# A change to a kernel

A Trainium2 kernel in raw Bass. Each change is traced through the code before it is run; then its result is given, and at the end why.

## The inputs

From the reference program:

~~~python
kernel_name = 'mk_early_fusion_d1_tok_img512_r4_da2184'
~~~

The reference program's inputs, by name, type and shape:

~~~text
x: float32 [16, 3, 224, 224]
txt: float32 [16, 128, 128]
L0_tok_W: float32 [128, 2352]
L0_tok_b: float32 [128]
L0_tok_class_token: float32 [1, 128]
L0_tok_pos_embed: float32 [65, 128]
L0_attn_Wqk: float32 [128, 256]
L0_attn_bqk: float32 [256]
L0_attn_lepe_w: float32 [128, 1, 3]
L0_attn_lepe_b: float32 [128]
L0_ffn_gate_w: float32 [8, 128]
L0_ffn_biases: float32 [8]
L0_ffn_w1: float32 [8, 128, 256]
L0_ffn_w3: float32 [8, 128, 256]
L0_ffn_w2: float32 [8, 256, 128]
L0_ffn_sw1: float32 [128, 256]
L0_ffn_sw3: float32 [128, 256]
L0_ffn_sw2: float32 [256, 128]
~~~

## The kernel

This version passes the check below. Parts that the changes do not touch are left out, as marked.

~~~python
import numpy as np
import concourse.bass as bass
from concourse import mybir
from contextlib import ExitStack
F32 = mybir.dt.float32
F32R = mybir.dt.float32r
BF16 = mybir.dt.bfloat16
I32 = mybir.dt.int32
U32 = mybir.dt.uint32
ALU = mybir.AluOpType
ACT = mybir.ActivationFunctionType
AX = mybir.AxisListType
P = 128
B, CH, IMG, GRID = 16, 3, 224, 8
PATCH = IMG // GRID
IN_D = CH * PATCH * PATCH
KB = IN_D // P
KR = IN_D - KB * P
D = 128
NP_, NT = GRID * GRID, 128
SEQ = 1 + NP_ + NT
NTOK = B * SEQ
H, HD = 8, 16
G = B // 2
LN_EPS, Z_EPS = 1e-5, 1e-6
E, HID = 8, 256
J = 3 * G + 1
CLS = J - 1
NID = J * P
CAP = 3328
TILES = (2 * NTOK - E) // P + E
ROW = D + 1
BIG = 1 << 20
U = 8
SLOTS = 2
FIRST = [(0, 4), (4, 9), (9, 14), (14, KB)]
FIRST_AT = {a: i for i, (a, _) in enumerate(FIRST)}
assert TILES % U == 0 and U % SLOTS == 0 and CAP >= NTOK + P and CAP % 256 == 0
C_ID, C_TRI, C_MASK = 0, P, 2 * P
C_COS = 3 * P
C_SIN = C_COS + 2 * HD
C_CHOICE = C_SIN + 2 * HD
C_RANK = C_CHOICE + E
C_BASE = C_RANK + E
C_ONES = C_BASE + E
C_IOTA = C_ONES + E
C_HALF = C_IOTA + TILES
C_SPLIT = C_HALF + 6
C_VALID = C_SPLIT + 4
C_BUF = C_VALID + 1
NCONST = C_BUF + U
# ... lines 52 to 80 left out
def build(nc, patches, txt, w_tok, cls, pos, wqk, bqk, small, gate_b,
          w1, w3, w2, sw1, sw3, sw2, consts, dests, out):
    xs_dram = nc.dram_tensor("xs_dram", [E * CAP + P, ROW], F32).ap()
    y_dram = nc.dram_tensor("y_dram", [2 * NID, D], F32).ap()
    ctx = ExitStack()
    with ctx:
        def sb(name, shape, dt=F32):
            return ctx.enter_context(nc.sbuf_tensor(name, shape, dt))
        def pb(name):
            return ctx.enter_context(nc.psum_tensor(name, [P, 512], F32))
        def sem(name):
            return ctx.enter_context(nc.semaphore(name))
        def sems(name, n):
            return [sem(f"{name}{i}") for i in range(n)]
# ... lines 95 to 131 left out
        att = sb("att", [P, 5, 3, 2 * D])
# ... lines 133 to 150 left out
        GATE_AT, PLACE_AT, TOTAL_AT = 400, 440, 480
# ... lines 152 to 198 left out
        YC = 6
        CHUNKS = [(a, min(a + YC, J)) for a in range(0, J, YC)]
        first_loaded = sems("first_loaded", len(FIRST))
        s_cst, s_wtok, s_cls, s_pos, s_wqk, s_bq, s_cols, s_ids, s_wexp = (
            sem(n) for n in ("s_cst", "s_wtok", "s_cls", "s_pos", "s_wqk", "s_bq", "s_cols", "s_ids", "s_wexp"))
        x_loaded, txt_loaded = sems("x_loaded", 2), sems("txt_loaded", 3)
        ones_set, turns_set, pad_set, ids_ready = sem("ones_set"), sem("turns_set"), sem("pad_set"), sem("ids_ready")
# ... lines 206 to 208 left out
        C_STAT, C_NM, C_FT, C_KVC = 1, 2, 3, 4
        C_LV, C_RS, C_ROW, C_COL, C_EX, C_SET = 1, 2, 3, 6, 7, 10
        C_ROWT, C_QK, C_QKT, C_KV = 1, 2, 3, 4
# ... lines 212 to 217 left out
        qka_done, qkb_done, exa_done, exb_done, fta_done, ftb_done = (
            sem(n) for n in ("qka_done", "qkb_done", "exa_done", "exb_done", "fta_done", "ftb_done"))
        cs_done, rr_done, ks_done = sem("cs_done"), sem("rr_done"), sem("ks_done")
        qT_done, qrT_done, qc_done, qrc_done = sem("qT_done"), sem("qrT_done"), sem("qc_done"), sem("qrc_done")
        kv_done, kst_done, kvt_done, kvm_done, ksm_done = (
# ... lines 223 to 226 left out
        sr_done, h2_done = sem("sr_done"), sem("h2_done")
# ... lines 228 to 248 left out
        def tiles_of(g):
            return list(range(3 * g, 3 * g + 3)) + ([CLS] if g == G - 1 else [])
        def rows_of(j):
            return B if j == CLS else P
# ... lines 253 to 260 left out
        SH = G + 1
# ... lines 262 to 264 left out
        EARLY = 6
# ... lines 266 to 287 left out
        def _(sp):
# ... lines 289 to 298 left out
            for g in range(1, G):
# ... lines 300 to 308 left out
                if g == 2:
                    sp.dma_start(sw13[:, 0:HID], sw1[:, :]).then_inc(s_wexp, 16)
                    sp.dma_start(sw13[:, HID:2 * HID], sw3[:, :]).then_inc(s_wexp, 16)
                    sp.dma_start(sw2_sb[:], sw2.rearrange("(k q) d -> q k d", q=P)).then_inc(s_wexp, 16)
                    sp.dma_start(w13[:, :, 0:HID], w1.rearrange("e d h -> d e h")).then_inc(s_wexp, 16)
                    sp.dma_start(w13[:, :, HID:2 * HID], w3.rearrange("e d h -> d e h")).then_inc(s_wexp, 16)
                    sp.dma_start(w2_sb[:], w2.rearrange("e (k q) d -> q e k d", q=P)).then_inc(s_wexp, 16)
            def loaded_values(name, ap, n, low, high):
                regs = [sp.alloc_register(f"{name}{i}") for i in range(n)]
# ... lines 318 to 359 left out
        def _(act):
            A = nc.scalar.activation
# ... lines 362 to 372 left out
            def inverse_log(g):
                act.wait_ge(den_done, g + 1)
                A(zl[:], bank[0 if g == G - 1 else 5][:, 0:2 * SEQ], ACT.Ln, bias=Z_EPS).then_inc(zl_done, 1)
            def inverse(g):
                act.wait_ge(zl_done, g + 1)
                after(act, ot_done, g)
                A(zr[:], zl[:], ACT.Exp, scale=-1.0).then_inc(zr_done, 1)
            def columns2(g):
                act.wait_ge(x2_turned, g + 1)
                nc.scalar.copy(x2T[:, 3 * P * g:3 * P * g + 3 * P], bank[6][:, 0:3 * P]).then_inc(x2T_done, 1)
            def columns1(g):
                act.wait_ge(xt_turned, g + 1)
                after(act, hl_done, g - 1)
                nc.scalar.copy(xT[g % 2][:, 2:2 * SEQ], bank[2][:, 0:2 * (SEQ - 1)]).then_inc(xT_done, 1)
            def scores(g):
                act.wait_ge(gate_done, g + 1)
                nc.scalar.copy(sc[:, 3 * g:3 * g + 3, :], bank[6][:, GATE_AT:GATE_AT + 3 * E].rearrange(
                    "p (j e) -> p j e", e=E)).then_inc(sc_done, 1)
            def exps_most(g):
                act.wait_ge(qka_done, g + 1)
                after(act, ftb_done, g)
                A(ex[:, 0:2, :], bank[0][:].rearrange("p (t c) -> p t c", t=2), ACT.Exp, bias=-1.0).then_inc(exa_done, 1)
            def exps_rest(g):
                act.wait_ge(qkb_done, g + 1)
                A(ex[:, 2, :], bank[1][:, 0:2 * D], ACT.Exp, bias=-1.0).then_inc(exb_done, 1)
            def centre_tap(g):
                act.wait_ge(xT_done, g + 1)
                after(act, s_done, g - 1)
                A(hl[g % 2][:], xT[g % 2][:], ACT.Identity, bias=cols[:, 3:4], scale=cols[:, 1:2]).then_inc(lc_done, 1)
            def queries(g):
                act.wait_ge(qT_done, g + 1)
                after(act, num_done, g)
                nc.scalar.copy(qq[:, 0, 1:SEQ, :].rearrange("p t b -> p (t b)"), bank[2][:, 0:2 * (SEQ - 1)]).then_inc(qc_done, 1)
            def turned_queries(g):
                act.wait_ge(qrT_done, g + 1)
                after(act, num_done, g)
                nc.scalar.copy(qq[:, 1, 1:SEQ, :].rearrange("p t b -> p (t b)"), bank[3][:, 0:2 * (SEQ - 1)]).then_inc(qrc_done, 1)
# ... lines 410 to 415 left out
            def rstd_texts(turn, first, end):
# ... lines 417 to 419 left out
                A(texts_of(rs1, first, end), texts_of(lv1, first, end), ACT.Exp, scale=-0.5).then_inc(rsx_done, 1)
            def rstd2(g):
                act.wait_ge(st2_done, g + 1)
                at = slice(3 * g, 3 * g + 3)
                A(lv2[:, at], mv2[:, at, 1], ACT.Ln, bias=LN_EPS).then_inc(lv2_done, 1)
                act.wait_ge(lv2_done, g + 1)
                A(rs2[:, at], lv2[:, at], ACT.Exp, scale=-0.5).then_inc(rs2_done, 1)
            def key_sums(g):
                act.wait_ge(kst_done, g + 1)
                for b in range(2):
                    last = A(ksm[:, b, :], mask, ACT.Copy, scale=kst[:, b:b + 1])
                last.then_inc(ksm_done, 1)
# ... lines 432 to 443 left out
            def by_turns(g):
                act.wait_ge(xrow_done, g + 1)
                after(act, kv_done, g - 1)
                for b in range(2):
                    last = A(xm[g % 2][:, b, :], xrow[g % 2][:, 0, :], ACT.Copy, scale=cst[:, C_HALF + b:C_HALF + b + 1])
                last.then_inc(xm_done, 1)
            def norm2(g):
                act.wait_ge(nm2_done, g + 1)
                for j in range(3 * g, 3 * g + 3):
                    last = A(xd[:, j, :, 0:D], hrow[:, j, :].rearrange("p (o d) -> p o d", o=1).broadcast_to([P, 2, D]),
                             ACT.Identity, bias=nm2[:, j:j + 1], scale=rs2[:, j:j + 1])
                last.then_inc(x2_done, 1)
# ... lines 456 to 461 left out
            act.wait_ge(cls_pe, C_ROWT)
            nc.scalar.copy(xclsT[:], bank[6][:, 0:B]).then_inc(cls_act, 1)
            for i in range(2):
                nc.scalar.copy(xT[i][:, 0:2], bank[6][:, 0:2]).then_inc(cls_act, 1)
            act.wait_ge(cls_pe, C_QK)
            A(ex_c[:], bank[1][0:B, 0:2 * D], ACT.Exp, bias=-1.0).then_inc(cls_act, 1)
            act.wait_ge(s_cols, 32)
            def round_w13(e):
                part = slice(e * 2 * HID, (e + 1) * 2 * HID)
                nc.scalar.copy(w13_h[:, part], w13_flat[:, part]).then_inc(wh_done, 1)
            for i in range(-1, G - 1):
                if i == 0:
                    act.wait_ge(cls_pe, C_QKT)
                    for k in range(2):
                        nc.scalar.copy(qq[:, k, 0, :], bank[6][:, 32:34]).then_inc(cls_act, 1)
                    nc.scalar.copy(kc[:], bank[6][:, 64:65]).then_inc(cls_act, 1)
                if i >= 1:
                    inverse(i - 1)
                if i >= 0:
                    exps_most(i)
                    by_turns(i)
                    exps_rest(i)
                    centre_tap(i)
                if i >= 1:
                    rstd2(i - 1)
                if i + 1 < G:
                    if i < 2:
                        rstd_texts(i + 2, i + 1, G if i == 1 else i + 2)
                    norm_texts(i + 1)
                if i >= 1:
                    norm2(i - 1)
                if i >= 0:
                    queries(i)
                if i >= 1:
                    columns2(i - 1)
                if i + 1 < G:
                    rstd1(i + 1)
                    norm_patches(i + 1)
                if i >= 0:
                    key_sums(i)
                if i >= 1:
                    scores(i - 1)
                if i >= 0:
                    turned_queries(i)
                if i + 1 < G:
                    columns1(i + 1)
                if i >= 0:
                    inverse_log(i)
            def shared_silu(c, m):
                n = shared_cols(c)[1]
                act.wait_ge(sh_up, 2 * c + m + 1)
                after(act, sh_mul, 2 * c - 1 + m)
                A(sh_s[m][:, 0:n], bank[up_banks(c, m)[0]][:, 0:n], ACT.Silu).then_inc(sh_act, 1)
            act.wait_ge(s_wexp, 96)
            act.wait_ge(tok_done, G)
            inverse(G - 2)
            exps_most(G - 1)
            exps_rest(G - 1)
            round_w13(0)
            centre_tap(G - 1)
            by_turns(G - 1)
            queries(G - 1)
            round_w13(1)
            round_w13(2)
            round_w13(3)
            key_sums(G - 1)
            rstd2(G - 2)
            turned_queries(G - 1)
            inverse_log(G - 1)
            inverse(G - 1)
            act.preload_act_table(ACT.Silu)
            norm2(G - 2)
            shared_silu(0, 0)
            act.wait_ge(s_done, G)
            nc.scalar.copy(s_col[:].rearrange("p (g b) -> p g b", b=2), s_all[:, :, 0:2]).then_inc(s_done, 1)
            columns2(G - 2)
            shared_silu(0, 1)
            act.preload_act_table_set("natural_log_exp_and_others")
            scores(G - 2)
            act.wait_ge(st2_done, G + 1)
            last_tiles = [(P, slice(3 * (G - 1), CLS)), (B, slice(CLS, J))]
            for rows, at in last_tiles:
                last = A(lv2[0:rows, at], mv2[0:rows, at, 1], ACT.Ln, bias=LN_EPS)
            last.then_inc(lv2_done, 1)
            act.wait_ge(lv2_done, G)
            for rows, at in last_tiles:
                last = A(rs2[0:rows, at], lv2[0:rows, at], ACT.Exp, scale=-0.5)
            last.then_inc(rs2_done, 1)
            act.preload_act_table(ACT.Silu)
            shared_silu(1, 0)
            shared_silu(1, 1)
            act.wait_ge(nm2_done, G)
            A(xd[:, CLS - 1, 0, 0:D], hrow[:, CLS - 1, :], ACT.Identity, bias=nm2[:, CLS - 1:CLS],
              scale=rs2[:, CLS - 1:CLS]).then_inc(x2_done, 1)
            shared_silu(2, 0)
            act.wait_ge(x2_turned, G)
            nc.scalar.copy(x2T[:, 3 * P * (G - 1):3 * P * (G - 1) + 3 * P + B], bank[6][:, 0:3 * P + B]).then_inc(x2T_done, 1)
            shared_silu(2, 1)
            act.wait_ge(gate_done, G)
            nc.scalar.copy(sc[:, 3 * (G - 1):CLS, :], bank[6][:, GATE_AT:GATE_AT + 3 * E].rearrange("p (j e) -> p j e", e=E))
            nc.scalar.copy(sc[0:B, CLS, :], bank[6][0:B, GATE_AT + 3 * E:GATE_AT + 4 * E]).then_inc(sc_done, 1)
            act.wait_ge(x2_done, G + 1)
            for j in tiles_of(G - 1):
                rows = rows_of(j)
                nc.scalar.copy(xd[0:rows, j, 1, 0:D], xd[0:rows, j, 0, 0:D]).then_inc(twice_done, 1)
            shared_silu(3, 0)
            round_w13(4)
            shared_silu(3, 1)
            round_w13(5)
            shared_silu(4, 0)
            round_w13(6)
            shared_silu(4, 1)
            shared_silu(5, 0)
            round_w13(7)
            shared_silu(5, 1)
            act.wait_ge(top_done, 1)
            A(sg[:], by_slot[:], ACT.Exp, scale=-1.0).then_inc(sg_done, 1)
            act.preload_act_table(ACT.Silu)
            def gate(n, u):
                at, q = slot(u, 0), u % 2
                act.wait_ge(up_done[at], turns(n, u, 0))
                after(act, hm_done[slot(u, 2)], turns(n, u, 2))
                A(hs[q][:], bank[2 + q][:, 0:HID], ACT.Silu).then_inc(silu_done[at], 1)
            def turned(n, u):
                at, q = slot(u, 1), (u - 1) % 2
                act.wait_ge(th_done[at], turns(n, u, 1))
                after(act, dn_done[slot(u, 3)], turns(n, u, 3))
                nc.scalar.copy(hmT[q][:], bank[4 + q][:, 0:HID].rearrange("p (m t) -> p m t", m=2)).then_inc(hmT_done[at], 1)
            def result(n, u):
                at, q, buf = slot(u, 2), u % 2, (u - 2) % U
                act.wait_ge(dn_done[at], turns(n, u, 2))
                after(act, y_sent[buf], 16 * (n - 1 if u < 2 else n))
                nc.scalar.copy(ys[buf][:], bank[6 + q][:, 0:D]).then_inc(ys_done[at], 1)
            def act_step(n, u):
                if exists(n, u, 0):
                    gate(n, u)
                if exists(n, u, 1):
                    turned(n, u)
                if exists(n, u, 2):
                    result(n, u)
            expert_steps(act, act_step, 2)
            def second_results(c):
                a = CHUNKS[c][0]
                act.wait_ge(y_loaded[1][c], 16)
                for j in range(a, weighed_by_act(c)):
                    last = A(y_rows[:, 1, j, :], y_rows[:, 1, j, :], ACT.Copy, scale=weight[:, 1, j:j + 1])
                last.then_inc(scaled, 1)
            act.wait_ge(weight_done, 1)
            shared_silu(EARLY, 0)
            shared_silu(EARLY, 1)
            shared_silu(EARLY + 1, 0)
            second_results(0)
            shared_silu(EARLY + 1, 1)
            shared_silu(EARLY + 2, 0)
            shared_silu(EARLY + 2, 1)
            for c in range(1, len(CHUNKS) - 1):
                second_results(c)
            for c in range(2, len(CHUNKS)):
                act.wait_ge(fin_done, c + 1)
                for dst, src in out_views(c)[1::2]:
# ... lines 622 to 663 left out
        def _(dve):
            V = nc.vector
            steps = [0]
            def then(ins):
                steps[0] += 1
                ins.then_inc(chain, 1)
                dve.wait_ge(chain, steps[0])
# ... lines 671 to 679 left out
            def less_mean(nm, mv, rs, rows, at):
                return V.scalar_tensor_tensor(out=nm[0:rows, at], in0=mv[0:rows, at, 0], scalar=-1.0, in1=rs[0:rows, at],
                                              op0=ALU.mult, op1=ALU.mult)
# ... lines 683 to 698 left out
            def mean2(g):
                dve.wait_ge(rs2_done, g + 1)
                less_mean(nm2, mv2, rs2, P, slice(3 * g, 3 * g + 3)).then_inc(nm2_done, 1)
            def elu_most(g):
                dve.wait_ge(exa_done, g + 1)
                after(dve, ks_done, g)
                V.scalar_tensor_tensor(out=ft[:, 0:2, :], in0=ex[:, 0:2, :], scalar=1.0,
                                       in1=bank[0][:].rearrange("p (t c) -> p t c", t=2),
                                       op0=ALU.min, op1=ALU.max).then_inc(fta_done, 1)
# ... lines 708 to 718 left out
            def turn(g):
                dve.wait_ge(cs_done, g + 1)
                after(dve, kv_done, g)
                after(dve, qrT_done, g)
                V.tensor_tensor(rr[:], cc[:], ss[:], ALU.add).then_inc(rr_done, 1)
            def heads(g):
                dve.wait_ge(kv_done, g + 1)
                after(dve, num_done, g)
                after(dve, ksm_done, g)
                V.tensor_tensor(kst[:], bank[4][:, 2 * D:2 * D + 2], kc[:].broadcast_to([P, 2]), ALU.add).then_inc(kst_done, 1)
                V.tensor_tensor(kvt[:], bank[4][:, 0:2 * D].rearrange("p (b c) -> p b c", b=2),
                                mask.rearrange("p (o c) -> p o c", o=1).broadcast_to([P, 2, D]), ALU.mult).then_inc(kvt_done, 1)
                dve.wait_ge(kvt_done, g + 1)
                V.tensor_tensor(kvm[:], kvt[:], kv_c[:].rearrange("p (o c) -> p o c", o=1).broadcast_to([P, 2, D]),
                                ALU.add).then_inc(kvm_done, 1)
            def tap_before(g):
                x, y, n = xT[g % 2], hl[g % 2], 2 * (SEQ - 1)
                dve.wait_ge(lc_done, g + 1)
                V.scalar_tensor_tensor(out=y[:, 2:2 + n], in0=x[:, 0:n], scalar=cols[:, 0:1], in1=y[:, 2:2 + n],
                                       op0=ALU.mult, op1=ALU.add).then_inc(tap_done, 1)
            def tap_behind(g):
                x, y, n = xT[g % 2], hl[g % 2], 2 * (SEQ - 1)
                dve.wait_ge(tap_done, g + 1)
                V.scalar_tensor_tensor(out=y[:, 0:n], in0=x[:, 2:2 + n], scalar=cols[:, 2:3], in1=y[:, 0:n],
                                       op0=ALU.mult, op1=ALU.add).then_inc(hl_done, 1)
            def attended(g):
                dve.wait_ge(zr_done, g + 1)
                dve.wait_ge(num_done, g + 1)
                V.tensor_tensor(ot[:], bank[4][:, 0:2 * SEQ], zr[:], ALU.mult).then_inc(ot_done, 1)
            def mixed(g):
                dve.wait_ge(ot_done, g + 1)
                dve.wait_ge(hl_done, g + 1)
                V.tensor_tensor(s_all[:, g, :], ot[:], hl[g % 2][:], ALU.add).then_inc(s_done, 1)
            def second_rows(g):
                dve.wait_ge(sr_done, g + 1)
                at = slice(3 * g, 3 * g + 3)
                V.tensor_tensor(hrow[:, at, :], bank[3][:, 0:3 * D].rearrange("p (t d) -> p t d", t=3), hrow[:, at, :],
                                ALU.add).then_inc(h2_done, 1)
            def second_stats(g):
                dve.wait_ge(h2_done, g + 1)
                tile_stats(st2, mv2, [3 * g, 3 * g + 1, 3 * g + 2], bs2, seen2).then_inc(st2_done, 1)
            def raw_best(g):
                for j in tiles_of(g):
                    V.max(raw8[:, j, :], sc[:, j, :]).then_inc(raw_done, 1)
            def choices(g):
                tiles = tiles_of(g)
                a, b, n = 3 * g, (J if g == G - 1 else 3 * g + 3), len(tiles)
                dve.wait_ge(sc_done, g + 1)
                then(V.tensor_tensor(scb[:, a:b, :], sc[:, a:b, :],
                                     gateb_sb[:].rearrange("p (o e) -> p o e", o=1).broadcast_to([P, n, E]), ALU.add))
                for j in tiles:
                    last = V.max(mx8[:, j, :], scb[:, j, :])
                if g < G - 1:
                    raw_best(g)
                then(last)
                for j in tiles:
                    last = V.max_index(ix8[:, j, :], mx8[:, j, :], scb[:, j, :])
                then(last)
                then(V.tensor_tensor(pick[:, a:b], cst[:, C_CHOICE:C_CHOICE + E].rearrange("p (o k e) -> p o k e", o=1, k=1)
                                     .broadcast_to([P, n, 2, E]),
                                     ix8[:, a:b, 0:2].rearrange("p j (k e) -> p j k e", e=1).broadcast_to([P, n, 2, E]),
                                     ALU.is_equal))
                if g == G - 1:
                    then(V.tensor_scalar(pick[:, CLS], pick[:, CLS], cst[:, C_VALID:C_VALID + 1], None, ALU.mult))
                then(V.tensor_tensor(bc[g][:, 1:1 + n, :], pick[:, a:b, 0, :], pick[:, a:b, 1, :], ALU.add))
                after_this = total[:] if g == G - 1 else bc[g + 1][:, 0, :]
                first = 0 if g > 0 else 1
                with nc.allow_low_precision(reason="whole numbers up to 25"):
                    V.tensor_reduce(after_this, bc[g][:, first:1 + n, :].rearrange("p j e -> p e j"), AX.X, ALU.add
                                    ).then_inc(both_done, 1)
            def positions(g):
                a, b = 3 * g, (J if g == G - 1 else 3 * g + 3)
                n = b - a
                dve.wait_ge(place_done, g + 1)
                V.tensor_tensor(prod[:, a:b], pick[:, a:b],
                                bank[6][:, PLACE_AT:PLACE_AT + n * E].rearrange("p (j k e) -> p j k e", k=1, e=E)
                                .broadcast_to([P, n, 2, E]), ALU.mult).then_inc(pr_done, 1)
                dve.wait_ge(pr_done, g + 1)
                V.tensor_reduce(pos_2[:, a:b, :], prod[:, a:b], AX.X, ALU.add).then_inc(slots_done, 1)
                dve.wait_ge(slots_done, g + 1)
                with nc.allow_low_precision(reason="whole numbers below 2 ** 24"):
                    V.tensor_reduce(pos_i[:, a:b, 0], pos_2[:, a:b, :], AX.X, ALU.min)
                    V.tensor_reduce(pos_i[:, a:b, 1], pos_2[:, a:b, :], AX.X, ALU.max).then_inc(pos_done, 1)
# ... lines 802 to 842 left out
            for i in range(G - 1):
                if i >= 1:
                    mean1(i)
                    heads(i - 1)
                    tap_behind(i - 1)
                if i == 1:
                    for g in range(4, G):
# ... lines 850 to 859 left out
                elu_rest(i)
                if i == 0:
                    mean_texts(2, 1, 2)
                if i >= 2:
                    positions(i - 2)
                if i >= 1:
                    mean2(i - 1)
                if i == 1:
                    mean_texts(3, 2, G)
                turn_parts(i)
                if i + 1 < G:
                    patch_rows(i + 1)
                turn(i)
                if i + 1 < G:
                    patch_stats(i + 1)
                tap_before(i)
                if i == 0:
                    text_stats(2)
                    text_stats(3)
            def shared_mul(c, m):
                n = shared_cols(c)[1]
                dve.wait_ge(sh_act, 2 * c + m + 1)
                if m == 0:
                    after(dve, sh_down, c)
                V.tensor_tensor(sh_h[m][:, 0:n], sh_s[m][:, 0:n], bank[up_banks(c, m)[1]][:, 0:n], ALU.mult
                                ).then_inc(sh_mul, 1)
            def shared_add(c):
                dve.wait_ge(sh_down, c + 1)
                if c < G:
                    V.tensor_tensor(hrow[:, 3 * c:3 * c + 3, :], bank[3][:, 0:3 * D].rearrange("p (t d) -> p t d", t=3),
                                    hrow[:, 3 * c:3 * c + 3, :], ALU.add).then_inc(sh_add, 1)
                else:
                    V.tensor_tensor(hrow[0:B, CLS, :], bank[3][0:B, 0:D], hrow[0:B, CLS, :], ALU.add).then_inc(sh_add, 1)
            def remainder_w13(e):
                dve.wait_ge(wh_done, e + 1)
                part = slice(e * 2 * HID, (e + 1) * 2 * HID)
                V.tensor_tensor(w13_l[:, part], w13_flat[:, part], w13_h[:, part], ALU.subtract).then_inc(wl_done, 1)
            def per_tile(ap):
                return ap.rearrange("p (j o) -> p j o", o=1).broadcast_to([P, ap.shape[1], E])
            def every_tile(ap):
                return ap.rearrange("p (o e) -> p o e", o=1).broadcast_to([P, TILES, E])
            iota = cst[:, C_IOTA:C_IOTA + TILES]
            mean1(G - 1)
            heads(G - 2)
            tap_behind(G - 2)
            choices(G - 3)
            attended(G - 2)
            mixed(G - 2)
            elu_most(G - 1)
            elu_rest(G - 1)
            turn_parts(G - 1)
            second_rows(G - 2)
            turn(G - 1)
            tap_before(G - 1)
            second_stats(G - 2)
            heads(G - 1)
            mean2(G - 2)
            positions(G - 3)
            tap_behind(G - 1)
            attended(G - 1)
            mixed(G - 1)
            remainder_w13(0)
            second_rows(G - 1)
            remainder_w13(1)
            second_stats(G - 1)
            shared_mul(0, 0)
            dve.wait_ge(sr_done, G + 1)
            V.tensor_tensor(hrow[0:B, CLS, :], bank[3][0:B, 3 * D:4 * D], hrow[0:B, CLS, :], ALU.add).then_inc(h2_done, 1)
            dve.wait_ge(h2_done, G + 1)
            tile_stats(st2, mv2, [CLS], bs2, seen2).then_inc(st2_done, 1)
            shared_mul(0, 1)
            choices(G - 2)
            dve.wait_ge(rs2_done, G)
            dve.wait_ge(st2_done, G + 1)
            for rows, at in ((P, slice(3 * (G - 1), CLS)), (B, slice(CLS, J))):
                last = less_mean(nm2, mv2, rs2, rows, at)
            last.then_inc(nm2_done, 1)
            dve.wait_ge(nm2_done, G)
            for j in (CLS - 3, CLS - 2, CLS):
                rows = rows_of(j)
                last = V.tensor_scalar(xd[0:rows, j, 0, 0:D], hrow[0:rows, j, :], rs2[0:rows, j:j + 1], nm2[0:rows, j:j + 1],
                                       ALU.mult, ALU.add)
            last.then_inc(x2_done, 1)
            positions(G - 2)
            shared_add(0)
            shared_mul(1, 0)
            shared_mul(1, 1)
            remainder_w13(2)
            remainder_w13(3)
            shared_mul(2, 0)
            shared_add(1)
            shared_mul(2, 1)
            choices(G - 1)
            shared_mul(3, 0)
            positions(G - 1)
            V.tensor_tensor(tab_p[:], bank[6][:, TOTAL_AT:TOTAL_AT + E], cst[:, C_BASE:C_BASE + E], ALU.add).then_inc(ends_done, 1)
            then(V.tensor_scalar(ti[:, 0, :], bank[6][:, TOTAL_AT:TOTAL_AT + E], float(P - 1), None, ALU.add))
            then(V.tensor_scalar(ti[:, 1, :], ti[:, 0, :], 7, None, ALU.arith_shift_right))
            then(V.tensor_copy(tf[:], ti[:, 1, :]))
            shared_add(2)
            V.tensor_scalar(t_w[:], tf[:], float(-P), float(CAP), ALU.mult, ALU.add)
            then(V.tensor_tensor_scan(te[:], cst[:, C_ONES:C_ONES + E], tf[:], 0.0, ALU.mult, ALU.add))
            then(V.tensor_tensor(ge[:], per_tile(iota), every_tile(te[:]), ALU.is_ge))
            shared_mul(3, 1)
            then(V.tensor_tensor(gn[:], ge[:], every_tile(t_w[:]), ALU.mult))
            then(V.tensor_reduce(t_s[:], gn[:], AX.X, ALU.add))
            then(V.scalar_tensor_tensor(out=t_r[:], in0=iota, scalar=float(P), in1=t_s[:], op0=ALU.mult, op1=ALU.add))
            V.tensor_scalar(tab_r[:], t_r[:], float(E * CAP), None, ALU.min).then_inc(tab_done, 1)
            shared_mul(4, 0)
            shared_add(3)
            shared_mul(4, 1)
            then(V.tensor_reduce(t_e[:], ge[:], AX.X, ALU.add))
            dve.wait_ge(tab_done, 1)
            V.tensor_scalar(tab_e[:], t_e[:], float(E - 1), float(2 * D), ALU.min, ALU.mult).then_inc(tab_done, 1)
            shared_add(4)
            for k in range(2):
                last = V.tensor_scalar(t_n[:, k, :], cst[:, C_BUF:C_BUF + U], te[:, E - 2 + k:E - 1 + k], None, ALU.add)
            then(last)
            then(V.tensor_copy(tab_n[:], t_n[:]))
            then(V.tensor_scalar(tab_n[:], tab_n[:], 3, None, ALU.arith_shift_right))
            V.tensor_scalar(tab_n[:], tab_n[:], 4, None, ALU.logical_shift_left).then_inc(tab_done, 1)
            shared_mul(5, 0)
            remainder_w13(4)
            shared_mul(5, 1)
            raw_best(G - 1)
            then(V.tensor_tensor(swap[:], ix8[:, :, 0], ix8[:, :, 1], ALU.is_gt))
            dve.wait_ge(raw_done, J)
            then(V.tensor_scalar(keep[:], swap[:], -1.0, 1.0, ALU.mult, ALU.add))
            best = raw8[:, :, 0:2].rearrange("p j k -> p k j")
            V.tensor_tensor(part[:, 0], best, keep[:].rearrange("p (k j) -> p k j", k=1).broadcast_to([P, 2, J]), ALU.mult)
            then(V.tensor_tensor(part[:, 1], best[:, ::-1, :], swap[:].rearrange("p (k j) -> p k j", k=1)
                                 .broadcast_to([P, 2, J]), ALU.mult))
            V.tensor_tensor(by_slot[:], part[:, 0], part[:, 1], ALU.add).then_inc(top_done, 1)
            for e in range(5, E):
                remainder_w13(e)
            shared_add(5)
            def weights(step):
                if step == 2:
                    dve.wait_ge(sg_done, 1)
                    then(V.tensor_scalar(sg[:], sg[:], 1.0, None, ALU.add))
                if step == 3:
                    then(V.reciprocal(sg[:], sg[:]))
                if step == 4:
                    then(V.tensor_tensor(mx[:], sg[:, 0, :], sg[:, 1, :], ALU.add))
                if step == 5:
                    then(V.reciprocal(mx[:], mx[:]))
                if step == 6:
                    for k in range(2):
                        last = V.tensor_tensor(weight[:, k, :], sg[:, k, :], mx[:], ALU.mult)
                    last.then_inc(weight_done, 1)
            def untransposed(n, u):
                q = u % 2
                dve.wait_ge(tx_done[slot(u, 0)], turns(n, u, 0))
                after(dve, up_done[slot(u, 2)], turns(n, u, 2))
                V.tensor_copy(xsT_h[q][:], bank[q][:, 0:P]).then_inc(xh_done, 1)
                dve.wait_ge(xh_done, U * n + u + 1)
                V.tensor_tensor(xsT_l[q][:], bank[q][:, 0:P], xsT_h[q][:], ALU.subtract
                                ).then_inc(xsT_done[slot(u, 0)], 1)
            def gated(n, u):
                at, q, buf = slot(u, 2), u % 2, (u - 2) % U
                after(dve, y_sent[buf], 16 * (n - 1 if u < 2 else n))
                V.tensor_copy(goal[buf][:], xs[buf][:, D:ROW])
                dve.wait_ge(silu_done[at], turns(n, u, 2))
                after(dve, th_done[slot(u, 4)], turns(n, u, 4))
                V.tensor_tensor(hm[q][:], hs[q][:], bank[2 + q][:, HID:2 * HID], ALU.mult).then_inc(hm_done[at], 1)
            def dve_step(n, u):
                if exists(n, u, 0):
                    untransposed(n, u)
                if exists(n, u, 2):
                    gated(n, u)
                if n == 0:
                    weights(u)
            expert_steps(dve, dve_step, 2)
            def first_results(c):
                a, b = CHUNKS[c]
                rows = rows_of(a)
                dve.wait_ge(y_loaded[0][c], 16)
                for j in range(a, b):
                    last = V.scalar_tensor_tensor(
                        out=hrow[0:rows, j, :], in0=y_rows[0:rows, 0, j, :], scalar=weight[0:rows, 0, j:j + 1],
                        in1=hrow[0:rows, j, :], op0=ALU.mult, op1=ALU.add)
                last.then_inc(fin_first, 1)
# ... lines 1042 to 1057 left out
            first_results(0)
            shared_mul(EARLY, 0)
            shared_mul(EARLY, 1)
            first_results(1)
            shared_mul(EARLY + 1, 0)
            shared_add(EARLY)
            first_results(2)
            all_results(0)
            shared_mul(EARLY + 1, 1)
            dve.wait_ge(sh_add, EARLY + 1)
            first_results(3)
            shared_mul(EARLY + 2, 0)
            dve.wait_ge(fin_first, 4)
            shared_add(EARLY + 1)
            shared_mul(EARLY + 2, 1)
            all_results(1)
            shared_add(EARLY + 2)
            dve.wait_ge(sh_add, EARLY + 3)
            first_results(4)
# ... lines 1077 to 1080 left out
        def _(pe):
            M, T = nc.tensor.matmul, nc.tensor.transpose
# ... lines 1083 to 1111 left out
            def project_rest(g):
                after(pe, ftb_done, g)
                project_tile(bank[1][:, 0:2 * D], text_cols(xT[g % 2], 2 + P, 1)).then_inc(qkb_done, 1)
            def mixed_rows(g):
                pe.wait_ge(s_done, g + 1)
                pe.wait_ge(qrc_done, g + 1)
                T(bank[3][:, 0:P], s_all[:, g, 2:2 + P], ident)
                for b in range(2):
                    last = T(bank[3][:, P * (1 + b):P * (2 + b)], text_cols(s_all[:, g, :], 2 + P, b), ident)
                last.then_inc(sr_done, 1)
            def mixed_cls():
                pe.wait_ge(s_done, G + 1)
                pe.wait_ge(h2_done, G)
                T(bank[3][0:B, 3 * P:4 * P], s_col[:], ident).then_inc(sr_done, 1)
# ... lines 1126 to 1130 left out
            def turn_queries(g):
# ... lines 1132 to 1139 left out
                last.then_inc(ks_done, 1)
            def turn_turned(g):
                after(pe, h2_done, g)
                if g == 0:
                    pe.wait_ge(hp_done, 2)
                feature_rows(bank[3], rr).then_inc(qrT_done, 1)
            def sums(g):
                pe.wait_ge(rr_done, g + 1)
                pe.wait_ge(xm_done, g + 1)
                after(pe, ot_done, g)
# ... lines 1150 to 1154 left out
            def attend(g):
                pe.wait_ge(qc_done, g + 1)
                pe.wait_ge(kvm_done, g + 1)
                pe.wait_ge(ksm_done, g + 1)
                after(pe, zl_done, g)
                den = bank[0 if g == G - 1 else 5]
                for b in range(2):
                    last = M(of_batch(den[:, 0:2 * SEQ], b), ksm[:, b, :], qq[:, 0, :, b], start=True, stop=True)
                last.then_inc(den_done, 1)
                pe.wait_ge(qrc_done, g + 1)
                for b in range(2):
                    last = M(of_batch(bank[4][:, 0:2 * SEQ], b), kvm[:, b, :], qq[:, 1, :, b], start=True, stop=True)
                last.then_inc(num_done, 1)
            def turn_second(g):
                pe.wait_ge(x2_done, g + 2 if g == G - 1 else g + 1)
                after(pe, pr_done, g)
                for t, j in enumerate(tiles_of(g)):
                    rows = rows_of(j)
                    last = T(bank[6][:, P * t:P * t + rows], xd[0:rows, j, 0, 0:D], ident[0:rows, 0:rows])
                last.then_inc(x2_turned, 1)
            def gate(g):
                pe.wait_ge(x2T_done, g + 1)
                for t, j in enumerate(tiles_of(g)):
                    rows = rows_of(j)
                    last = M(bank[6][0:rows, GATE_AT + E * t:GATE_AT + E * t + E], x2T[:, P * j:P * j + rows], gate_sb,
                             start=True, stop=True)
                last.then_inc(gate_done, 1)
            def place(g):
                n = len(tiles_of(g))
                pe.wait_ge(both_done, g + 1)
                ps = bank[6][:, PLACE_AT:PLACE_AT + n * E]
                M(ps, tri_b[:], bc[g][:, 1:1 + n, :], start=True, stop=False)
                M(ps, ones_b[0:1, :], base_b[:, 0:n, :], start=False, stop=False)
                if g > 0:
                    M(ps, ones_b[:], bc[g][:, 0:1, :].broadcast_to([P, n, E]), start=False, stop=False)
                for t in range(n - 1):
                    last = M(bank[6][:, PLACE_AT + (t + 1) * E:PLACE_AT + n * E], ones_b[:],
                             bc[g][:, 1 + t:2 + t, :].broadcast_to([P, n - 1 - t, E]), start=False, stop=(t == n - 2))
                if g == G - 1:
                    last = M(bank[6][:, TOTAL_AT:TOTAL_AT + E], ones_b[:], total[:], start=True, stop=True)
                last.then_inc(place_done, 1)
# ... lines 1196 to 1221 left out
            for i in range(1, G - 1):
# ... lines 1223 to 1225 left out
                if i >= 2:
                    turn_second(i - 2)
                sums(i - 1)
                turn_turned(i - 1)
                if i >= 2:
                    gate(i - 2)
                turn_rows(i)
                attend(i - 1)
# ... lines 1234 to 1236 left out
                mixed_rows(i - 1)
                project_rest(i)
                if i + 1 < G:
                    tokens(i + 1, 1)
                if i >= 2:
                    place(i - 2)
                if i + 1 < G:
                    tokens(i + 1, 2)
            def shared_up(c, m):
                at, n = shared_cols(c)
                first, second = up_banks(c, m)
                after(pe, sh_mul, 2 * c + m - 2)
                if c == 0 and m == 0:
                    pe.wait_ge(hp_done, G)
                    pe.wait_ge(zl_done, G - 1)
                if c == 0 and m == 1:
                    pe.wait_ge(ftb_done, G)
                if c == 1 and m == 0:
                    pe.wait_ge(ot_done, G)
                x = x2T[:, at:at + n]
                M(bank[second][:, 0:n], sw13[:, HID + P * m:HID + P * m + P], x, start=True, stop=True)
                if c == 0 and m == 1:
                    pe.wait_ge(qc_done, G)
                M(bank[first][:, 0:n], sw13[:, P * m:P * m + P], x, start=True, stop=True).then_inc(sh_up, 1)
            def shared_down(c):
                n = shared_cols(c)[1]
                after(pe, sh_add, c)
                if c == 0:
                    pe.wait_ge(h2_done, G + 1)
                pe.wait_ge(sh_mul, 2 * c + 2)
                for t in range(max(n // P, 1)):
                    rows = min(n, P)
                    for m in range(2):
                        last = M(bank[3][0:rows, D * t:D * t + D], sh_h[m][:, P * t:P * t + rows], sw2_sb[:, m, :],
                                 start=(m == 0), stop=(m == 1))
                last.then_inc(sh_down, 1)
            tokens(G - 1, 3)
            turn_queries(G - 2)
            turn_second(G - 3)
            sums(G - 2)
            turn_turned(G - 2)
            gate(G - 3)
            turn_rows(G - 1)
            attend(G - 2)
            project_most(G - 1)
            project_rest(G - 1)
            pe.wait_ge(s_wexp, 96)
            turn_queries(G - 1)
            mixed_rows(G - 2)
            place(G - 3)
            shared_up(0, 0)
            sums(G - 1)
            turn_turned(G - 1)
            attend(G - 1)
            shared_up(0, 1)
            mixed_rows(G - 1)
            shared_up(1, 0)
            turn_second(G - 2)
            mixed_cls()
            gate(G - 2)
            shared_up(1, 1)
            shared_down(0)
            shared_up(2, 0)
            place(G - 2)
            shared_up(2, 1)
            shared_down(1)
            turn_second(G - 1)
            gate(G - 1)
            shared_up(3, 0)
            shared_down(2)
            place(G - 1)
            shared_up(3, 1)
            shared_up(4, 0)
            shared_up(4, 1)
            shared_down(3)
            shared_up(5, 0)
            shared_down(4)
            shared_up(5, 1)
            shared_down(EARLY - 1)
            pe.wait_ge(sh_add, EARLY)
            pe.wait_ge(tab_done, 2)
            at_regs = [[pe.alloc_register(f"at_w2_{k}_{u}") for u in range(U)] for k in range(2)]
            def expert_at(n, u, back):
                t = U * n + u - back
                return pe.snap(at_regs[t // U % 2][t % U], min_val=0, max_val=(E - 1) * 2 * D)
            def transposed(n, u):
                q = u % 2
                if u == 0:
                    pe.reg_load(at_regs[n % 2], tab_e[0:1, U * n:U * n + U])
                pe.wait_ge(xs_loaded[u], 16 * n + 16)
                T(bank[q][:, 0:P], xs[u][:, 0:D], ident).then_inc(tx_done[slot(u, 0)], 1)
            def up(n, u):
                at, q = slot(u, 2), u % 2
                first = expert_at(n, u, 2)
                pe.wait_ge(xsT_done[at], turns(n, u, 2))
                terms = [(xsT_h, w13_h), (xsT_h, w13_l), (xsT_l, w13_h)]
                for i, (x, w) in enumerate(terms):
                    last = M(bank[2 + q][:, 0:2 * HID], x[q][:], w[:, bass.ds(first * 2, 2 * HID)],
                             start=(i == 0), stop=(i == 2))
                last.then_inc(up_done[at], 1)
            def hidden(n, u):
                at, q = slot(u, 3), (u - 1) % 2
                pe.wait_ge(hm_done[at], turns(n, u, 3))
                for m in range(2):
                    last = T(bank[4 + q][:, P * m:P * m + P], hm[q][:, P * m:P * m + P], ident)
                last.then_inc(th_done[at], 1)
            def down(n, u):
                at, q = slot(u, 4), u % 2
                w = w2_sb[:].rearrange("p e k d -> p (e k d)")
                first = expert_at(n, u, 4)
                pe.wait_ge(hmT_done[at], turns(n, u, 4))
                after(pe, ys_done[slot(u, 6)], turns(n, u, 6))
                for m in range(2):
                    last = M(bank[6 + q][:, 0:D], hmT[q][:, m, :], w[:, bass.ds(first + m * D, D)],
                             start=(m == 0), stop=(m == 1))
                last.then_inc(dn_done[at], 1)
            def pe_step(n, u):
                if exists(n, u, 2):
                    up(n, u)
                if exists(n, u, 0):
                    transposed(n, u)
# ... lines 1358 to 1362 left out
            expert_steps(pe, pe_step, 4)
            shared_up(EARLY, 0)
            for k in range(SLOTS):
                pe.wait_ge(ys_done[k], TILES // SLOTS)
            for c in range(EARLY, SH):
                shared_up(c, 1)
                if c + 1 < SH:
                    shared_up(c + 1, 0)
                shared_down(c)
_OUT = (NTOK, D)
def kernel(x, txt, L0_tok_W, L0_tok_b, L0_tok_class_token, L0_tok_pos_embed, L0_attn_Wqk, L0_attn_bqk,
# ... lines 1374 to 1398 left out
    args = [nc.dram_tensor(k, a.shape, mybir.dt.from_np(a.dtype), kind="ExternalInput").ap()
            for k, a in arrays.items()]
    args.append(nc.dram_tensor("out_tokens", _OUT, F32, kind="ExternalOutput").ap())
# ... lines 1402 to 1405 left out
~~~

## The check

Each version is built for the chip and then run in the instruction-level simulator with its race detector on. The run must end, and the outputs must be finite and agree with the reference within bounds. A version can fail by a data race, a semaphore race, a deadlock, NaN or inf, wrong values, a read of memory that it has not written, or a refusal by the build. The simulator fills memory that was never written with NaN and refuses most reads of bytes that still belong to an earlier tile.

## Change 1, to the kernel above

~~~diff
--- before.py
+++ after.py
@@ -505,6 +505,8 @@
                     turned_queries(i)
                 if i + 1 < G:
                     columns1(i + 1)
+                if i == G - 2:
+                    centre_tap(G - 1)
                 if i >= 0:
                     inverse_log(i)
             def shared_silu(c, m):
@@ -518,26 +520,25 @@
             exps_most(G - 1)
             exps_rest(G - 1)
             round_w13(0)
-            centre_tap(G - 1)
+            round_w13(1)
+            queries(G - 1)
             by_turns(G - 1)
-            queries(G - 1)
-            round_w13(1)
             round_w13(2)
-            round_w13(3)
+            turned_queries(G - 1)
+            rstd2(G - 2)
             key_sums(G - 1)
-            rstd2(G - 2)
-            turned_queries(G - 1)
+            norm2(G - 2)
             inverse_log(G - 1)
             inverse(G - 1)
+            columns2(G - 2)
             act.preload_act_table(ACT.Silu)
-            norm2(G - 2)
             shared_silu(0, 0)
+            scores(G - 2)
             act.wait_ge(s_done, G)
             nc.scalar.copy(s_col[:].rearrange("p (g b) -> p g b", b=2), s_all[:, :, 0:2]).then_inc(s_done, 1)
-            columns2(G - 2)
             shared_silu(0, 1)
+            round_w13(3)
             act.preload_act_table_set("natural_log_exp_and_others")
-            scores(G - 2)
             act.wait_ge(st2_done, G + 1)
             last_tiles = [(P, slice(3 * (G - 1), CLS)), (B, slice(CLS, J))]
             for rows, at in last_tiles:
@@ -550,13 +551,15 @@
             act.preload_act_table(ACT.Silu)
             shared_silu(1, 0)
             shared_silu(1, 1)
+            shared_silu(2, 0)
+            round_w13(4)
             act.wait_ge(nm2_done, G)
             A(xd[:, CLS - 1, 0, 0:D], hrow[:, CLS - 1, :], ACT.Identity, bias=nm2[:, CLS - 1:CLS],
               scale=rs2[:, CLS - 1:CLS]).then_inc(x2_done, 1)
-            shared_silu(2, 0)
+            shared_silu(2, 1)
             act.wait_ge(x2_turned, G)
             nc.scalar.copy(x2T[:, 3 * P * (G - 1):3 * P * (G - 1) + 3 * P + B], bank[6][:, 0:3 * P + B]).then_inc(x2T_done, 1)
-            shared_silu(2, 1)
+            round_w13(5)
             act.wait_ge(gate_done, G)
             nc.scalar.copy(sc[:, 3 * (G - 1):CLS, :], bank[6][:, GATE_AT:GATE_AT + 3 * E].rearrange("p (j e) -> p j e", e=E))
             nc.scalar.copy(sc[0:B, CLS, :], bank[6][0:B, GATE_AT + 3 * E:GATE_AT + 4 * E]).then_inc(sc_done, 1)
@@ -564,15 +567,13 @@
             for j in tiles_of(G - 1):
                 rows = rows_of(j)
                 nc.scalar.copy(xd[0:rows, j, 1, 0:D], xd[0:rows, j, 0, 0:D]).then_inc(twice_done, 1)
+            round_w13(6)
             shared_silu(3, 0)
-            round_w13(4)
             shared_silu(3, 1)
-            round_w13(5)
+            round_w13(7)
             shared_silu(4, 0)
-            round_w13(6)
             shared_silu(4, 1)
             shared_silu(5, 0)
-            round_w13(7)
             shared_silu(5, 1)
             act.wait_ge(top_done, 1)
             A(sg[:], by_slot[:], ACT.Exp, scale=-1.0).then_inc(sg_done, 1)
@@ -903,6 +904,7 @@
             heads(G - 2)
             tap_behind(G - 2)
             choices(G - 3)
+            tap_before(G - 1)
             attended(G - 2)
             mixed(G - 2)
             elu_most(G - 1)
@@ -910,77 +912,80 @@
             turn_parts(G - 1)
             second_rows(G - 2)
             turn(G - 1)
-            tap_before(G - 1)
             second_stats(G - 2)
             heads(G - 1)
             mean2(G - 2)
+            tap_behind(G - 1)
+            remainder_w13(0)
             positions(G - 3)
-            tap_behind(G - 1)
+            remainder_w13(1)
             attended(G - 1)
             mixed(G - 1)
-            remainder_w13(0)
+            remainder_w13(2)
             second_rows(G - 1)
-            remainder_w13(1)
+            shared_mul(0, 0)
             second_stats(G - 1)
-            shared_mul(0, 0)
             dve.wait_ge(sr_done, G + 1)
             V.tensor_tensor(hrow[0:B, CLS, :], bank[3][0:B, 3 * D:4 * D], hrow[0:B, CLS, :], ALU.add).then_inc(h2_done, 1)
+            shared_mul(0, 1)
             dve.wait_ge(h2_done, G + 1)
             tile_stats(st2, mv2, [CLS], bs2, seen2).then_inc(st2_done, 1)
-            shared_mul(0, 1)
             choices(G - 2)
+            shared_add(0)
+            shared_mul(1, 0)
             dve.wait_ge(rs2_done, G)
             dve.wait_ge(st2_done, G + 1)
             for rows, at in ((P, slice(3 * (G - 1), CLS)), (B, slice(CLS, J))):
                 last = less_mean(nm2, mv2, rs2, rows, at)
             last.then_inc(nm2_done, 1)
+            shared_mul(1, 1)
+            positions(G - 2)
             dve.wait_ge(nm2_done, G)
             for j in (CLS - 3, CLS - 2, CLS):
                 rows = rows_of(j)
                 last = V.tensor_scalar(xd[0:rows, j, 0, 0:D], hrow[0:rows, j, :], rs2[0:rows, j:j + 1], nm2[0:rows, j:j + 1],
                                        ALU.mult, ALU.add)
             last.then_inc(x2_done, 1)
-            positions(G - 2)
-            shared_add(0)
-            shared_mul(1, 0)
-            shared_mul(1, 1)
-            remainder_w13(2)
             remainder_w13(3)
             shared_mul(2, 0)
+            shared_mul(2, 1)
+            remainder_w13(4)
             shared_add(1)
-            shared_mul(2, 1)
             choices(G - 1)
-            shared_mul(3, 0)
             positions(G - 1)
             V.tensor_tensor(tab_p[:], bank[6][:, TOTAL_AT:TOTAL_AT + E], cst[:, C_BASE:C_BASE + E], ALU.add).then_inc(ends_done, 1)
+            shared_add(2)
+            shared_mul(3, 0)
+            shared_mul(3, 1)
+            remainder_w13(5)
             then(V.tensor_scalar(ti[:, 0, :], bank[6][:, TOTAL_AT:TOTAL_AT + E], float(P - 1), None, ALU.add))
             then(V.tensor_scalar(ti[:, 1, :], ti[:, 0, :], 7, None, ALU.arith_shift_right))
             then(V.tensor_copy(tf[:], ti[:, 1, :]))
-            shared_add(2)
+            shared_mul(4, 0)
+            shared_add(3)
+            shared_mul(4, 1)
             V.tensor_scalar(t_w[:], tf[:], float(-P), float(CAP), ALU.mult, ALU.add)
             then(V.tensor_tensor_scan(te[:], cst[:, C_ONES:C_ONES + E], tf[:], 0.0, ALU.mult, ALU.add))
             then(V.tensor_tensor(ge[:], per_tile(iota), every_tile(te[:]), ALU.is_ge))
-            shared_mul(3, 1)
+            remainder_w13(6)
             then(V.tensor_tensor(gn[:], ge[:], every_tile(t_w[:]), ALU.mult))
             then(V.tensor_reduce(t_s[:], gn[:], AX.X, ALU.add))
             then(V.scalar_tensor_tensor(out=t_r[:], in0=iota, scalar=float(P), in1=t_s[:], op0=ALU.mult, op1=ALU.add))
             V.tensor_scalar(tab_r[:], t_r[:], float(E * CAP), None, ALU.min).then_inc(tab_done, 1)
-            shared_mul(4, 0)
-            shared_add(3)
-            shared_mul(4, 1)
+            shared_add(4)
+            shared_mul(5, 0)
+            shared_mul(5, 1)
+            remainder_w13(7)
             then(V.tensor_reduce(t_e[:], ge[:], AX.X, ALU.add))
             dve.wait_ge(tab_done, 1)
             V.tensor_scalar(tab_e[:], t_e[:], float(E - 1), float(2 * D), ALU.min, ALU.mult).then_inc(tab_done, 1)
-            shared_add(4)
+            shared_add(5)
             for k in range(2):
                 last = V.tensor_scalar(t_n[:, k, :], cst[:, C_BUF:C_BUF + U], te[:, E - 2 + k:E - 1 + k], None, ALU.add)
             then(last)
             then(V.tensor_copy(tab_n[:], t_n[:]))
             then(V.tensor_scalar(tab_n[:], tab_n[:], 3, None, ALU.arith_shift_right))
             V.tensor_scalar(tab_n[:], tab_n[:], 4, None, ALU.logical_shift_left).then_inc(tab_done, 1)
-            shared_mul(5, 0)
-            remainder_w13(4)
-            shared_mul(5, 1)
             raw_best(G - 1)
             then(V.tensor_tensor(swap[:], ix8[:, :, 0], ix8[:, :, 1], ALU.is_gt))
             dve.wait_ge(raw_done, J)
@@ -990,9 +995,6 @@
             then(V.tensor_tensor(part[:, 1], best[:, ::-1, :], swap[:].rearrange("p (k j) -> p k j", k=1)
                                  .broadcast_to([P, 2, J]), ALU.mult))
             V.tensor_tensor(by_slot[:], part[:, 0], part[:, 1], ALU.add).then_inc(top_done, 1)
-            for e in range(5, E):
-                remainder_w13(e)
-            shared_add(5)
             def weights(step):
                 if step == 2:
                     dve.wait_ge(sg_done, 1)
@@ -1280,20 +1282,21 @@
             attend(G - 2)
             project_most(G - 1)
             project_rest(G - 1)
-            pe.wait_ge(s_wexp, 96)
+            place(G - 3)
             turn_queries(G - 1)
             mixed_rows(G - 2)
-            place(G - 3)
+            pe.wait_ge(s_wexp, 96)
             shared_up(0, 0)
+            pe.wait_ge(rr_done, G)
+            turn_turned(G - 1)
             sums(G - 1)
-            turn_turned(G - 1)
+            shared_up(0, 1)
             attend(G - 1)
-            shared_up(0, 1)
+            turn_second(G - 2)
+            gate(G - 2)
             mixed_rows(G - 1)
             shared_up(1, 0)
-            turn_second(G - 2)
             mixed_cls()
-            gate(G - 2)
             shared_up(1, 1)
             shared_down(0)
             shared_up(2, 0)
@@ -1302,13 +1305,13 @@
             shared_down(1)
             turn_second(G - 1)
             gate(G - 1)
+            shared_down(2)
             shared_up(3, 0)
-            shared_down(2)
             place(G - 1)
             shared_up(3, 1)
             shared_up(4, 0)
+            shared_down(3)
             shared_up(4, 1)
-            shared_down(3)
             shared_up(5, 0)
             shared_down(4)
             shared_up(5, 1)
~~~

### Trace

1. The diff in order.
 - ACT loop: `centre_tap(7)` moves into trip i=6 (`xT[1]`, `hl[1]`, `lc_done`).
 - ACT tail: `round_w13`, `queries`, `by_turns`, `turned_queries`, `rstd2`, `key_sums`, `norm2(6)`, `columns2(6)`, `scores(6)` and the silus change places (banks 2, 3, 6, `x2T`, `sc`, `w13_h`, `sh_s`).
 - DVE: `tap_before(7)` precedes `attended(6)`. Remainders, `shared_mul`, `shared_add`, `positions` and the table arithmetic interleave anew (`w13_l`, `sh_h`, `hrow`, banks 3, 6).
 - PE: `place(5)` and `turn_turned(7)` move up, with a new `rr_done` wait; `shared_up(0,1)` passes `attend(7)`; `turn_second(6)` and `gate(6)` pass `mixed_rows(7)`; three `shared_down` calls move.
 No buffer is added.

2. Can the early `centre_tap(7)` overwrite `hl[1]` while it is in use? It waits `xT_done` 8, just produced by `columns1(7)`, and `after(act, s_done, g - 1)` names 6, the count `mixed(5)` gives. The body of `after` is left out; every printed use reads as a wait for that count. DVE's `tap_before(7)` waits `lc_done` 8, which ACT reaches before `inverse_log(6)`. Thus `attended(6)` (`zr_done` 7) behind it forms no circle.

3. PE: does `turn_turned(7)` lose protection by leaving its place behind `sums(7)`? That place gave it `rr_done` 8; `pe.wait_ge(rr_done, G)` is now explicit. Bank 3 holds `mixed_rows(6)`, read by `second_rows(6)`; `after(pe, h2_done, g)` waits 7. `sums(7)` retains its `xm_done`, `rr_done` and `ot_done` waits. Then `mixed_rows(7)` waits `qrc_done` 8 before it rewrites bank 3. Closed.

4. `shared_up(0,1)` crosses only `attend(7)`, which writes banks 0 and 4. `up_banks` is not printed. Could a bank coincide? In the starting order the same call followed `attend(7)` without waiting `zl_done` 8 or `ot_done` 8, so a target in bank 0 or 4 would have collided with the ACT or DVE read there; those banks are therefore excluded by that version's clean check. Its old users are guarded by `ftb_done` 8 and `qc_done` 8. The Trainium skill's PSUM page makes simultaneous engine access to a bank and quadrant an error, so this separation matters.

5. Bank 6. `place(5)` waits `both_done` 6, behind `sc_done` 6, so the ACT score read is over. `turn_second(6)` waits `x2_done` 7 and `pr_done` 6, so `positions(5)` has read. `gate(6)` waits `x2T_done` 7 from `columns2(6)`; `place(6)` waits `both_done` 7; `turn_second(7)` waits `pr_done` 7. The delayed `ti` reads TOTAL; the next writer is the expert `down`, behind PE's `tab_done` 2, which follows `ti`. No overlap.

6. Middle deadlock run. PE `turn_turned(7)`, `sums(7)` yield `qrT_done` 8 and `kv_done` 8. ACT `turned_queries(7)`, then `rstd2(6)` (`st2_done` 7, issued before `heads(7)`). DVE `heads(7)`, `mean2(6)` give `kst_done` 8 and `nm2_done` 7; ACT passes `key_sums(7)` and `norm2(6)`. PE `attend(7)` finds `ksm_done` 8. DVE `positions(5)` finds `place_done` 6. PE passes `turn_second(6)`; ACT `columns2(6)` releases `gate(6)`; `scores(6)` follows. DVE `mixed(7)` gives `s_done` 8, ACT makes 9, and `mixed_cls` gives `sr_done` 9 after `h2_done` 8. It advances.

7. Shared path. DVE's `shared_add(0)` needs `sh_down` 1: `shared_down(0)` needs `sh_mul` 2 and `h2_done` 9, both issued earlier. `shared_mul(1,0)` needs `sh_act` 3, after ACT's `st2_done` 9. `shared_silu(2,0)` needs `sh_mul` 3 and `shared_silu(2,1)` needs 4, both given before `positions(6)`. `shared_mul(2,0)` needs `sh_down` 2: `shared_down(1)` needs `sh_add` 1, `sh_mul` 4. Moved `shared_down(2)` needs `sh_add` 2, `sh_mul` 6, both before `choices(7)`. `shared_down(3)` needs 3 and 8; `shared_up(4,1)` needs 7. Finally `shared_down(5)` needs `sh_add` 5, `sh_mul` 12, given before DVE waits in `shared_add(5)`. No circle.

8. Remainders: each `wh_done` e+1 has its round ahead; number 4 waits 5, given before ACT's `nm2_done` wait, number 7 waits 8, given before `shared_silu(4,0)`. Might `w13_l` share bytes with `att`? Declarations are left out. `remainder_w13(0)` stands behind `kv_done` 8, and `turn_turned(7)` now precedes `sums(7)`, so PE's feature reads would be over; the rest of the layout is unseen.

9. DVE read-after-write: the skill's Vector page denies program order alone. `mixed` waits `hl_done`; statistics wait `h2_done`; `xd` waits `nm2_done`; table values use `then`. `hrow` groups 0–5 changed by `shared_add` were normalised earlier. `x2_done` 9 needs both late increments; DVE's comes after `positions(6)`, so it cannot meet the wait for 7.

10. Forecast: a pass. The riskiest move is `turn_turned(7)` ahead of `sums(7)`, closed by `pe.wait_ge(rr_done, G)`. Residual risk is hidden aliasing.

Verdict before the run: it passes the check (chance of passing: 83 in 100).

### Result

The version passed the check. It also gave the right result on a Trainium2 chip.

## Why change 1 passed

A near version failed with a data race:

~~~text
RaceCondition: Single-core race (core 0)
READ(att) without proper synchronization with prior op WRITE(att) which is DVE instruction #322, but this READ is only synchronized with DVE instructions through #321.
Prior Instruction I-2714 : DVE TensorTensor wait:S[qrT_done]>=7 out=[dt.float32@att_set+3072:[[3840, 128], [1, 768]]] in=[dt.float32@att_set+1536:[[3840, 128], [1, 768]], dt.float32@att_set+2304:[[3840, 128], [1, 768]]] op=AluOpType.add  update:S[rr_done]++1
[cut]
~~~

From that version to this one:

~~~diff
--- before.py
+++ after.py
@@ -1288,4 +1288,5 @@
             pe.wait_ge(s_wexp, 96)
             shared_up(0, 0)
+            pe.wait_ge(rr_done, G)
             turn_turned(G - 1)
             sums(G - 1)
~~~

The break was where `turn_turned(G - 1)` moved ahead of `sums(G - 1)`. `feature_rows(bank[3], rr)` reads `rr`, which DVE's `turn(7)` writes and announces by `rr_done`. In the starting kernel PE met `pe.wait_ge(rr_done, g + 1)` in `sums(7)` first. The moved call's own printed wait, `after(pe, h2_done, g)`, only reaches `second_rows(6)`, and DVE issues `turn(7)` directly after that. The added `pe.wait_ge(rr_done, G)` asks for 8 and covers the write.

The near version lacks only that line. Its message names the writer: a TensorTensor add waiting `qrT_done` 7 and incrementing `rr_done`, which is `turn(7)`, DVE #322. The reader is ordered only through #321, very likely `second_rows(6)`, the wait on `h2_done`. The reading instruction is cut, so it is likely one of the PE reads in `feature_rows`. The output, 768 floats from offset 3072, is the last of the five 3 by 256 slots of `att`, so `rr` lies in `att`.

The deciding rule comes from the code and the message: a consumer on another engine than its producer, with no barrier between, needs a wait that covers the last producer, and a wait on an earlier DVE instruction does not. The architecture page agrees that engines synchronize only through semaphores.

The trace in hindsight. Step 3 decided it: it saw that the old place gave `rr_done` 8 and that the new line replaces it. The near run confirms that this was the live hazard. Step 1 is false in "three `shared_down` calls move": only `shared_down(2)` and `shared_down(3)` move. The other counts recomputed, in steps 2 and 5 to 9, agree with the printed code.

Step 4 leaned on the unprinted `up_banks` and inferred the banks from the clean starting version; step 8 left the aliasing of `w13_l` with `att` open, as the declarations are not printed. The pass found no conflict from either under the simulator. Step 2 took the meaning of `after` from its uses.

To carry over. When a call is moved ahead of a neighbour on the same engine, list the waits that neighbour made for it, and check that the moved call's remaining waits reach the last writer of what it reads, not merely an earlier instruction of that writer's engine.
